# A change to a kernel

A Trainium2 kernel in raw Bass. Each change is traced through the code before it is run; then its result is given, and at the end why.

## The inputs

From the reference program:

~~~python
kernel_name = 'mk_sandwich_d1_jaxref_r4_f94bd4'
~~~

The reference program's inputs, by name, type and shape:

~~~text
L0_attn_hidden_states: float32 [4, 1024, 256]
L0_attn_Wq: float32 [256, 256]
L0_attn_Wk: float32 [256, 256]
L0_attn_Wv: float32 [256, 256]
L0_attn_Wb: float32 [4, 256]
L0_attn_conv_q: float32 [256, 4]
L0_attn_conv_k: float32 [256, 4]
L0_attn_conv_v: float32 [256, 4]
L0_attn_fir_s: float32 [4, 64, 3]
L0_attn_fir_m: float32 [4, 64, 15]
L0_attn_fir_l: float32 [4, 64, 63]
L0_attn_gate_w: float32 [4, 5, 256]
L0_attn_gate_b: float32 [4, 5]
L0_attn_log_temp: float32 [4, 1]
L0_attn_eps_param: float32 [4, 1]
L0_attn_norm_w: float32 [64]
L0_attn_Wo: float32 [256, 256]
L0_ffn_W_r: float32 [256, 256]
L0_ffn_W_k: float32 [256, 256]
L0_ffn_W_v: float32 [256, 256]
L0_ffn_mu_r: float32 [256]
L0_ffn_mu_k: float32 [256]
~~~

## The kernel

This version passes the check below. Parts that the changes do not touch are left out, as marked.

~~~python
from contextlib import ExitStack
import concourse.bass as bass
from concourse import mybir
F32 = mybir.dt.float32
ALU = mybir.AluOpType
ACT = mybir.ActivationFunctionType
AX = mybir.AxisListType.X
P = 128
B, L, D, H = 4, 1024, 256, 4
DK = D // H
C = 64
N = L // C
HALVES = D // P
PAIRS = H // 2
U = PAIRS * B
G4 = B
BLK = B * N
TAPS = 4
PAD = TAPS - 1
LP = L + PAD
NG = 6
# ... lines 22 to 27 left out
HALF = C // 2
# ... lines 29 to 31 left out
TILES = D // 4
# ... lines 33 to 35 left out
FG = D // GC
EPS, L2EPS = 1e-5, 1e-6
G_SHIFTED, G_STEPS = 5, 11
C_R, C_ID, C_UP, C_ONE = 0, 64, 192, 256
NONE = 4
NCONST = C_ONE + NONE
NSMALL = 3 * HALVES * TAPS + 2 * HALVES + 1 + PAIRS * 5 + 2 * PAIRS
def build(nc, x, out, wgate, consts, smalls, wq, wk, wv, wo, wr, wfk, wfv, fl, fms):
    ctx = ExitStack()
    with ctx:
        def sb(name, shape):
            return ctx.enter_context(nc.sbuf_tensor(name, shape, F32))
# ... lines 48 to 54 stand in the diff
        cst = sb("cst", [P, NCONST])
        ident = cst[:, C_ID:C_ID + P]
        rstack = cst[:, C_R:C_R + C]
# ... lines 58 to 64 stand in the diff
        norm_w = small[:, 28:29]
        gb = small[:, 29:39].rearrange("p (r g) -> p r g", r=PAIRS)
        inv_temp = small[:, 39:41]
        mix_eps = small[:, 41:43]
        neg_half = sb("neg_half", [P, U])
        powers = sb("powers", [P, 2, U])
        mix_scale = sb("mix_scale", [P, PAIRS])
# ... lines 72 to 77 stand in the diff
        vwin = arena[:, 0:A_V].rearrange("p (c w) -> p c w", w=BLK)
        toep = arena[:, A_V:A_V + A_T].rearrange("p (i f c t) -> p i f c t", i=2, f=NF, c=GC)
        def carve(whole, at, *shape):
            n = 1
            for k in shape:
                n *= k
            view = whole[:, at[0]:at[0] + n]
            at[0] += n
            if len(shape) == 2:
                return view.rearrange("p (a b) -> p a b", b=shape[1])
            if len(shape) == 3:
                return view.rearrange("p (a b c) -> p a b c", b=shape[1], c=shape[2])
            return view
        M_TILES = L // P
# ... lines 92 to 102 stand in the diff
        G_blk, Y_blk, Y_tok, W_u = carve(seq, sc, HALF, HALF), carve(seq, sc, HALF, HALF), carve(seq, sc, 2 * U, C), carve(seq, sc, 2 * U, C)
        G_off, Q_off = carve(seq, sc, 2 * U, HALF), carve(seq, sc, U, HALF)
        prod = carve(seq, sc, HALF * HALF // 4)
        ssel = carve(seq, sc, RING, 2, U)
        beta_at = sc[0]
        beta_T = carve(seq, sc, PAIRS, P)
        beta_blk = carve(seq, sc, GROUPS, HALF)
        d2_blk = carve(seq, sc, 1, HALF)
        sf = [0]
        fprod = carve(seq, sf, 2 * FPAIRS, 2 * ROW)
        fsum = carve(seq, sf, 2 * FPAIRS, P)
        fgate = carve(seq, sf, PAIRS, 2 * ROW)
# ... lines 115 to 118 left out
        stats_a = sb("stats_a", [P, M_TILES, 6])
        mv_a = sb("mv_a", [P, M_TILES, 2])
        ve_a = sb("ve_a", [P, M_TILES])
        rs_a = sb("rs_a", [P, M_TILES])
        cva = sb("cva", [P, 2, 256])
        ac = [0]
        def take(*shape):
            return carve(arena, ac, *shape)
        kq, atT = take(RING * U, 2, C), take(RING * U, C)
        xwin, cv, sq, G_tok = take(2 * HALVES, B, C + PAD), take(4, B, C), take(2 * U, C), take(2 * U, C)
        v_c, vp, S, rest, ut, ov, o1, o2, osq, o_n, oT, k_tok = (take(U, DK) for _ in range(12))
        x_in, t1, xn2, th, f2, t3, y_out = (take(2, D) for _ in range(7))
        rk = take(2, U)
        qs, oms, ro = (take(1, U) for _ in range(3))
        xf = take(HALVES, B, C + 1)
# ... lines 134 to 136 left out
        kq5 = kq.rearrange("p (s u) i t -> p s u i t", s=RING)
        atT4 = atT.rearrange("p (s u) t -> p s u t", s=RING)
# ... lines 139 to 147 stand in the diff
            "beta_mm", "beta_T", "beta_out", "beta_in",
            "state_zero", "window_even_in", "window_odd_in", "v_in", "x_in", *(f"{k}_{x}" for k in ("proj", "tap", "conv", "silu", "square") for x in KQ),
# ... lines 150 to 155 left out
        block = ctx.enter_context(nc.Block())
        x4 = x.rearrange("b (n t) c -> b n t c", t=C)
# ... lines 158 to 164 stand in the diff
            return n % RING
        def group_first(n):
# ... lines 167 to 174 left out
        def units(ap, k=C):
            return ap.rearrange("p (u k) -> p u k", k=k)
# ... lines 177 to 213 stand in the diff
            def window_in(m):
                if m >= N:
# ... lines 216 to 219 left out
                for hf in range(HALVES):
                    sp.dma_start(xwin4[:, m % 2, hf], xnT_dram[:, hf, :, C * m:C * m + C + PAD]).then_inc(
                        s["window_odd_in" if m % 2 else "window_even_in"], 16)
# ... lines 223 to 229 stand in the diff
                    for j in range(2):
                        sp.dma_start(x_in[HH[bb], j, :], x4[2 * j + bb, n]).then_inc(s["x_in"], 16)
            def rows_out(n):
                sp.wait_ge(s["y_out"], n + 1)
                for bb in range(2):
                    for j in range(2):
                        sp.dma_start(out4[2 * j + bb, n], y_out[HH[bb], j, :]).then_inc(s["stored"], 16)
# ... lines 237 to 241 left out
            def blocks_in(g):
# ... lines 243 to 245 left out
                for i in range(GROUP):
                    m = GROUP * g + i
                    for half in range(2):
                        for hh in range(2):
                            at_ = 32 * i + 16 * half + 8 * hh
                            first = m * P * U * C + hh * C * U * C + half * (HALF * U * C + HALF)
                            src = bass.AP(g_dram.tensor, g_dram.offset + first, [[C, U], [U * C, HALF], [1, HALF]])
                            sp.dma_start(G_blk[at_:at_ + U], src).then_inc(s["g_blk_in"], 16)
# ... lines 254 to 256 left out
            def solved_in(n):
# ... lines 258 to 263 left out
                for hh in range(2):
                    rows = slice(C * hh, C * hh + HALF)
                    src = bass.AP(g_dram.tensor, g_dram.offset + n * P * U * C + hh * C * U * C + HALF,
                                  [[U * C, HALF], [C, U], [1, HALF]])
                    sp.dma_start(G_off4[rows, n % 2], src).then_inc(landed, 16)
                    for half in range(2):
                        rows = slice(C * hh + HALF * half, C * hh + HALF * half + HALF)
                        first = g * P * HALF * HALF + (32 * i + 16 * half + 8 * hh) * HALF * HALF
                        src = bass.AP(y_dram.tensor, y_dram.offset + first, [[HALF, HALF], [HALF * HALF, U], [1, HALF]])
                        sp.dma_start(Y_tok4[rows, n % 2, :, HALF * half:HALF * half + HALF], src).then_inc(landed, 16)
            sp.wait_ge(s["beta_T"], PAIRS)
            for pr in range(PAIRS):
                for q in range(4):
                    hh, half = divmod(q, 2)
                    dst = bass.AP(beta_dram.tensor, beta_dram.offset + HALF * (16 * half + 8 * hh + G4 * pr),
                                  [[HALF, B], [HALF * P // GROUP, N], [1, HALF]])
                    sp.dma_start(dst, beta_T[0:BLK, pr, HALF * q:HALF * q + HALF]).then_inc(s["beta_out"], 16)
            sp.wait_ge(s["beta_out"], 16 * 4 * PAIRS)
# ... lines 282 to 289 stand in the diff
            values_in(0)
            rows_in(0)
            def chunk_step(n):
                m = n + LEAD
                if 0 <= n and n + 2 <= N:
                    values_in(n + 1)
                if m < N:
# ... lines 297 to 300 left out
                if 0 <= n + 2 < N and n + 2 >= 0:
# ... lines 302 to 306 left out
                if 0 <= n and n + 1 < N:
                    rows_in(n + 1)
            for n in range(-LEAD, N + 1):
                chunk_step(n)
            sp.wait_ge(s["stored"], 64 * N)
        @block.gpsimd
        def _(pool):
# ... lines 314 to 329 stand in the diff
                pool.wait_ge(s["fir_prod"], 2 * h + 2)
                if h >= FPAIRS:
# ... lines 332 to 342 left out
            def row_gate(g, n):
                return gates[:, g, :, :].rearrange("p r (b n) -> p (r b) n", n=N)[:, :, bass.ds(n, 1)]
            def norms(n):
# ... lines 346 to 348 left out
                pool.tensor_tensor(rk, ssel[:, slot_of(n)], powers[:, :, :], ALU.pow).then_inc(s["norms"], 1)
                pool.wait_ge(s["norms"], 2 * n + 1)
                pool.wait_ge(s["o1"], n)
# ... lines 352 to 364 stand in the diff
                pool.wait_ge(s["ov"], 2 * n + 1)
                ov4 = ov.rearrange("p u (d o) -> p u d o", o=1)
                pool.tensor_tensor(ov4, ov4, local, ALU.add).then_inc(s["ov"], 1)
            STEPS = HALF - 1
# ... lines 369 to 377 left out
            def solve_column(g, j):
                rows, cols = HALF - 1 - j, j + 1
                done = 2 * STEPS * g + 2 * j
# ... lines 381 to 386 left out
                if j:
                    pool.wait_ge(s["solve"], done)
                pool.tensor_tensor(part, below, above, ALU.mult).then_inc(s["solve"], 1)
                pool.wait_ge(s["solve"], done + 1)
                last = pool.tensor_tensor(into, into, part, ALU.add)
                last.then_inc(s["solve"], 1)
                if j == STEPS - 1:
                    pool.wait_ge(s["solve"], done + 2)
                    pool.nop().then_inc(s["solved"], 1)
            def power(n, src_sem, per, dst_sem, dst, src, k):
                pool.wait_ge(s[src_sem], n * per + per)
                pool.tensor_tensor(dst, src, half8 if k == U else neg_half[:, 0:k], ALU.pow).then_inc(s[dst_sem], 1)
# ... lines 399 to 418 left out
            def chunk_step(n):
# ... lines 420 to 423 left out
                if now:
                    power(n, "oms", 2, "ro", ro, oms, U)
# ... lines 426 to 438 left out
                    power(n, "st2", 3, "r2", rs[:, 1], ve[:, 1], 2)
            for n in range(-LEAD, N + 1):
# ... lines 441 to 456 stand in the diff
                act.wait_ge(s["a_vT"], b * 8 + (i - 1 if i >= 2 else 0))
                act.activation(cva[:, i % 2, :], bank[2 + i % 2][:, PAD:PAD + 256], ACT.Copy,
# ... lines 459 to 465 stand in the diff
                act.wait_ge(s["a_win"], b * 8 + i + 1)
                act.activation(vwin[:, P * (i % 2):P * (i % 2) + P, bass.ds(b * N + 4 * (i // 2), 4)],
# ... lines 468 to 508 stand in the diff
            act.wait_ge(s["beta_mm"], 1)
            for pr in range(PAIRS):
                act.activation(beta_T[0:BLK, pr, :], bank[6 + pr][0:BLK, 2 * ROW:2 * ROW + P], ACT.Copy).then_inc(s["beta_T"], 1)
            for m in range(TILES // 4):
                act.wait_ge(s["fir_turn"], 4 * m + 4)
                act.activation(fir[:, 8 * (m % 8):8 * (m % 8) + 8, m // 8, :],
                               bank[4 + m % 2][:, :].rearrange("p (d w) -> p d w", w=BLK), ACT.Copy).then_inc(s["fir_out"], 1)
            act.wait_ge(s["fir_mm"], TILES)
            def tap(m, t):
                act.wait_ge(s["proj_" + KQ[t]], m + 1)
                act.wait_ge(s["silu_" + KQ[t]], m)
                act.activation(cv[:, t], bank[t % 2][:, 0:B * (C + PAD)].rearrange("p (b t) -> p b t", b=B)[:, :, PAD:],
                               ACT.Copy, scale=conv_w[:, 1 - t // 2, t % 2, PAD:PAD + 1]).then_inc(s["tap_" + KQ[t]], 1)
            def silu(m, t):
                kind, g = t // 2, t % 2
# ... lines 524 to 526 left out
                act.activation(kq5[:, slot_of(m), grp(g), kind, :], cv[:, t], ACT.Silu).then_inc(s["silu_" + KQ[t]], 1)
            def square(m, t):
                kind, g = t // 2, t % 2
                act.wait_ge(s["silu_" + KQ[t]], m + 1)
                act.wait_ge(s["sumsq_" + "kq"[kind]], m)
                act.activation(sq[:, U * kind + G4 * g:U * kind + G4 * g + G4, :], kq5[:, slot_of(m), grp(g), kind, :],
                               ACT.Square).then_inc(s["square_" + KQ[t]], 1)
            def gram_out(m, g):
# ... lines 535 to 538 left out
                act.activation(G_tok4[:, m % 2, grp(g), :], units(bank[2][:, :], P)[:, :, 0:C], ACT.Copy).then_inc(s[f"g_tok_{g}"], 1)
            def ktok_out(n):
                act.wait_ge(s["ktr"], n + 1)
                act.wait_ge(s["state"], n)
                act.activation(k_tok, units(bank[0][:, :]), ACT.Copy).then_inc(s["ktok"], 1)
            def off_out(n):
                act.wait_ge(s["off_a"], n + 1)
                act.wait_ge(s["off_b"], n)
                act.activation(Q_off, bank[3][:, 0:U * HALF].rearrange("p (u k) -> p u k", k=HALF), ACT.Copy).then_inc(s["q_off"], 1)
            def u_out(n):
                act.wait_ge(s["umm"], n * 1 + 1)
                act.activation(ut, units(bank[4][:, :]), ACT.Copy).then_inc(s["ut"], 1)
            def state_out(n):
                act.wait_ge(s["state"], n * 1 + 1)
                act.wait_ge(s["omm"], n * 1 + 1)
                act.activation(S, units(bank[7][:, :]), ACT.Copy).then_inc(s["S"], 1)
# ... lines 555 to 557 left out
            def oT_out(n):
                act.wait_ge(s["oT_mm"], n * 1 + 1)
                act.activation(oT, units(bank[4][:, :]), ACT.Copy, scale=norm_w[:, 0:1]).then_inc(s["oT"], 1)
            def xf_out(n):
                act.wait_ge(s["xT"], n * 1 + 1)
                act.wait_ge(s["halo"], n * 1 + 1)
                for hf in range(HALVES):
                    act.activation(xf[:, hf, :, 1:], bank[4][:, 256 * hf:256 * hf + 256].rearrange("p (b t) -> p b t", b=B),
                                   ACT.Copy).then_inc(s["xf"], 1)
# ... lines 567 to 619 left out
                    gram_out(m, 1)
            for n in range(-LEAD, N + 1):
# ... lines 622 to 652 stand in the diff
                        nc.vector.scalar_tensor_tensor(cva[:, i, :], bank[2 + i][:, j:j + 256],
# ... lines 654 to 677 stand in the diff
                ins.then_inc(s["g_step"], 1)
                dve.wait_ge(s["g_step"], steps[0])
            mixing = gates[:, 0:5]
            mx4 = gmax[:, :, :].rearrange("p r (w o) -> p o r w", o=1).broadcast_to((P, 5, PAIRS, BLK))
            def gates_shifted():
                dve.wait_ge(s["a_gate_out"], 8 * B)
                dve.wait_ge(s["g_exp"], 1)
                then(nc.vector.tensor_scalar(mix_eps[:, :], mix_eps[:, :], 0.0, 0.2, ALU.max, ALU.min))
                then(nc.vector.tensor_scalar(mix_scale[:, :], mix_eps[:, :], -5.0, 1.0, ALU.mult, ALU.add))
                for g in range(5):
                    for pr in range(PAIRS):
                        last = nc.vector.tensor_scalar(gates[:, g, pr, :], gates[:, g, pr, :], gb[:, pr, g:g + 1],
                                                       inv_temp[:, pr:pr + 1], ALU.add, ALU.mult)
                then(last)
# ... lines 692 to 702 stand in the diff
            then(nc.vector.reciprocal(gmax[:, :, :], gmax[:, :, :]))
            for pr in range(PAIRS):
                last = nc.vector.tensor_scalar(gmax[:, pr, :], gmax[:, pr, :], mix_scale[:, pr:pr + 1], None, ALU.mult)
            then(last)
            then(nc.vector.tensor_tensor(mixing, mixing, mx4, ALU.mult))
            for pr in range(PAIRS):
                last = nc.vector.tensor_scalar(mixing[:, :, pr, :], mixing[:, :, pr, :], mix_eps[:, pr:pr + 1], None, ALU.add)
# ... lines 710 to 719 stand in the diff
                if q >= 2 * FPAIRS:
                    dve.wait_ge(s["fir_sum"], (q - 2 * FPAIRS) // 2 + 1)
# ... lines 722 to 727 left out
            def per_row(ap, g=None):
                v = ap.rearrange("p a (u o) -> p (a u) o", o=1)
                return v.broadcast_to((P, U, C)) if g is None else v[:, grp(g)].broadcast_to((P, G4, C))
            def conv(n, t):
                ps = bank[t % 2][:, 0:B * (C + PAD)].rearrange("p (b t) -> p b t", b=B)
                for j in range(PAD):
# ... lines 734 to 775 left out
            def rest_in(n):
# ... lines 777 to 779 left out
                nc.vector.tensor_tensor(rest, vp, units(bank[4][:, :]), ALU.subtract).then_inc(s["rest"], 1)
            def o_scaled(n):
# ... lines 782 to 784 left out
                nc.vector.tensor_tensor(o1, units(bank[5][:, :]), per_row(qs), ALU.mult).then_inc(s["o1"], 1)
# ... lines 786 to 790 left out
            def o_meansq(n):
# ... lines 792 to 794 left out
                nc.vector.tensor_scalar(oms[:, 0], oms[:, 0], 1.0 / DK, EPS, ALU.mult, ALU.add).then_inc(s["oms"], 1)
# ... lines 796 to 798 left out
                nc.vector.tensor_tensor(o_n, o2, per_row(ro), ALU.mult).then_inc(s["on"], 1)
# ... lines 800 to 907 left out
            for n in range(-LEAD, N + 1):
                chunk_step(n)
        @block.tensor
# ... lines 911 to 974 stand in the diff
                    pe.wait_ge(s["toep_odd_in" if g % 2 else "toep_even_in"], 32 * (g // 2 + 1))
                if q >= 4:
                    pe.wait_ge(s["fir_prod"], q - 3)
                out_ = bank[q % 4][:, 0:2 * ROW].rearrange("p (f w) -> p f w", f=NF)
                for hh in range(2):
                    for i in range(2):
                        d = 2 * dp + i
                        cin = (GC // 2) * hh + d % (GC // 2)
                        last = mm(out_[HH[i], :, 64 * hh:64 * hh + C], vwin[:, P * pr + 64 * hh + d, :],
                                  toep[:, g % 2, :, cin, :], start=True, stop=True)
                last.then_inc(s["fir_mm"], 1)
            def fir_turn(q):
# ... lines 987 to 989 left out
                nc.tensor.transpose(bank[4 + q // 4 % 2][:, P * (q % 4):P * (q % 4) + P], fsum[:, q % (2 * FPAIRS), :],
                                    ident).then_inc(s["fir_turn"], 1)
            def fir_gates(pr):
# ... lines 993 to 997 left out
            def beta_turn():
                for pr in range(PAIRS):
                    pe.wait_ge(s["fgate"], pr + 1)
                    last = mm(bank[6 + pr][0:BLK, 2 * ROW:2 * ROW + P], gates[:, 5, pr, :], ident, start=True, stop=True)
# ... lines 1002 to 1014 left out
            pe.wait_ge(s["fir_prod"], TILES)
# ... lines 1016 to 1021 stand in the diff
            def proj(m, kind, g):
                if kind == 0:
# ... lines 1024 to 1031 left out
                for kh in range(HALVES):
                    last = mm(bank[g][:, 0:B * (C + PAD)], w["kq"[kind]][:, kh, P * g:P * g + P],
                              xwin4[:, m % 2, kh], start=(kh == 0), stop=(kh == 1))
                last.then_inc(s["proj_" + KQ[2 * kind + g]], 1)
            def sumsq(m, kind):
                for x in KQ[2 * kind:2 * kind + 2]:
                    pe.wait_ge(s["square_" + x], m + 1)
                pe.wait_ge(s["conv_q1"], 3 * m + 3)
                for u in range(U):
# ... lines 1041 to 1043 left out
                last.then_inc(s["sumsq_" + "kq"[kind]], 1)
            def k_turn(n):
                pe.wait_ge(s["silu_k0"], n + 1)
                pe.wait_ge(s["silu_k1"], n + 1)
                pe.wait_ge(s["conv_q0"], 3 * min(n - 1 + LEAD, N - 1) + 3)
# ... lines 1049 to 1126 left out
            def y_rows(n):
                pe.wait_ge(s["oT"], n + 1)
                pe.wait_ge(s["rl"], n)
                tokens(oT.rearrange("p (r b) t -> p r (b t)", r=PAIRS), w["o"], bank[5]).then_inc(s["ymm"], 1)
            def x_turn(n):
                pe.wait_ge(s["xn2"], n + 1)
                pe.wait_ge(s["ut"], min(n + 2, N))
# ... lines 1134 to 1139 left out
            def ffn_k(n):
                pe.wait_ge(s["mix_k"], 2 * n + 2)
                pe.wait_ge(s["t1"], n + 1)
                pe.wait_ge(s["o1"], min(n + 2, N))
# ... lines 1144 to 1152 left out
            def ffn_v(n):
                pe.wait_ge(s["ka"], n * 1 + 1)
                pe.wait_ge(s["th"], n * 1 + 1)
                tokens(ka, w["fv"], bank[6]).then_inc(s["vmm"], 1)
# ... lines 1157 to 1198 left out
def constants():
# ... lines 1200 to 1203 left out
    c[:, C_ID:C_ID + P] = np.eye(P)
# ... lines 1205 to 1208 left out
def kernel(**inputs):
    import numpy as np
    import concourse.bacc as bacc
    from concourse.bass_utils import run_bass_kernel_spmd
    g = {k[3:]: np.asarray(v) for k, v in inputs.items()}
    order = np.arange(D).reshape(PAIRS, 2, 2 * C // GC, GC // 2).transpose(0, 2, 1, 3).reshape(D)
    def padded(f):
        taps = f.reshape(D, -1)[order].T
        rows = np.zeros((ROWS, D), f.dtype)
        rows[P - taps.shape[0]:P] = taps
        at = np.arange(P)[:, None] + np.arange(C - 1, -1, -1)
        return rows.reshape(ROWS, FG, GC)[at].transpose(2, 0, 3, 1)
    def per_head(v):
# ... lines 1222 to 1228 stand in the diff
        "smalls": np.concatenate([
            *(g[k].reshape(HALVES, P, TAPS).transpose(1, 0, 2).reshape(P, -1) for k in ("attn_conv_q", "attn_conv_k", "attn_conv_v")),
            *(g[k].reshape(HALVES, P).T for k in ("ffn_mu_r", "ffn_mu_k")),
            np.tile(g["attn_norm_w"], 2)[:, None],
            *(per_head(g[k]) for k in ("attn_gate_b", "attn_log_temp", "attn_eps_param"))], axis=1),
        "fl": padded(g["attn_fir_l"]),
        "fms": np.stack([padded(g["attn_fir_m"]), padded(g["attn_fir_s"])], axis=2)[:, MS0:],
    }
    arrays = {k: np.ascontiguousarray(v) for k, v in arrays.items()}
    nc = bacc.Bacc("TRN2", target_bir_lowering=False, num_devices=1)
    a = {k: nc.dram_tensor(k, v.shape, F32, kind="ExternalInput").ap() for k, v in arrays.items()}
    out = nc.dram_tensor("out", (B, L, D), F32, kind="ExternalOutput").ap()
    build(nc, a["x"], out, *(a[k] for k in (
        "wgate", "consts", "smalls", "wq", "wk", "wv", "wo", "wr", "wfk", "wfv", "fl", "fms")))
    r = run_bass_kernel_spmd(nc, [arrays], core_ids=[0])
    return r.results[0]["out"]
~~~

## The check

Each version is built for the chip and then run in the instruction-level simulator with its race detector on. The run must end, and the outputs must be finite and agree with the reference within bounds. A version can fail by a data race, a semaphore race, a deadlock, NaN or inf, wrong values, a read of memory that it has not written, or a refusal by the build. The simulator fills memory that was never written with NaN and refuses most reads of bytes that still belong to an earlier tile.

## Change 1, to the kernel above

~~~diff
--- before.py
+++ after.py
@@ -48,7 +48,7 @@
         def sem(name):
             return ctx.enter_context(nc.semaphore(name))
         xnT_dram = nc.dram_tensor("xnT_scratch", (P, HALVES, B, LP), F32, kind="Internal").ap()
-        v_dram = nc.dram_tensor("v_scratch", (N, P, U, DK), F32, kind="Internal").ap()
+        v_dram = nc.dram_tensor("v_scratch", (N, C, PAIRS, B, P), F32, kind="Internal").ap()
         g_dram = nc.dram_tensor("gram_scratch", (N, P, U * C), F32, kind="Internal").ap()
         y_dram = nc.dram_tensor("solved_scratch", (GROUPS, P, HALF * HALF), F32, kind="Internal").ap()
         beta_dram = nc.dram_tensor("beta_scratch", (GROUPS, P, HALF), F32, kind="Internal").ap()
@@ -58,7 +58,7 @@
         up = cst[:, C_UP:C_UP + C]
         ones = cst[:, C_ONE:C_ONE + NONE]
         w = {k: sb("w_" + k, [P, HALVES, D]) for k in ("q", "k", "v", "o", "r", "fk", "fv")}
-        w_gate = sb("w_gate", [P, HALVES, H * NG])
+        w_gate = sb("w_gate", [P, HALVES, 32])
         small = sb("small", [P, NSMALL])
         conv_w = small[:, 0:24].rearrange("p (i h k) -> p i h k", i=3, h=HALVES)
         mu = small[:, 24:28].rearrange("p (i h) -> p i h", i=2)
@@ -72,6 +72,7 @@
         gates = sb("gates", [P, NG, PAIRS, BLK])
         gmax = sb("gmax", [P, PAIRS, BLK])
         fir = sb("fir", [P, DK, PAIRS, BLK])
+        fir_flat = fir.rearrange("p d r w -> p (d r w)")
         A_V = BLK * D
         A_T = 2 * NF * C * GC
         arena = sb("arena", [P, A_V + A_T])
@@ -92,11 +93,13 @@
         SA = 2 * M_TILES * D + HALVES * LP + HALVES * (C + L) + N * PAIRS * DK
         seq = sb("seq", [P, SA])
         sa = [0]
-        xa = carve(seq, sa, M_TILES, D)
+        sx = [0]
+        xa2 = [carve(seq, sa, M_TILES, D), carve(fir_flat, sx, M_TILES, D)]
         xna = carve(seq, sa, M_TILES, D)
-        xnT = carve(seq, sa, HALVES, LP)
+        xnT2 = [carve(seq, sa, HALVES, LP), carve(fir_flat, sx, HALVES, LP)]
         vT = carve(seq, sa, HALVES, C + L)
-        vb = carve(seq, sa, N, PAIRS, DK)
+        vb2 = [carve(seq, sa, N // 2, PAIRS, P), carve(fir_flat, sx, N // 2, PAIRS, P)]
+        gT = carve(fir_flat, sx, 2 * P)
         sc = [0]
         dx, xr, xk, rl, ka = (carve(seq, sc, HALVES, B * C) for _ in range(5))
         x1 = carve(seq, sc, 2, 2, D)
@@ -139,9 +142,9 @@
         xwin4 = xwin.rearrange("p (s h) b t -> p s h b t", s=2)
         bank = [ctx.enter_context(nc.psum_tensor(f"bank{i}", [P, 512], F32)) for i in range(8)]
         s = {n: sem(n) for n in (
-            "consts_in", "weights_in", "half_set", "pads_set",
-            "xa_in", "a_stats", "a_rs", "a_normed", "a_xT", "a_xT_out", "a_xT_stored", "a_proj",
-            "a_tap", "a_conv", "a_vT", "a_win", "a_win_out", "a_vb", "a_vb_stored", "a_gate",
+            "consts_in", "wv_in", "small_in", "wgate_in", "weights_in", "half_set", "pads_set",
+            "xa_even_first_in", "xa_even_last_in", "xa_odd_first_in", "xa_odd_last_in", "a_stats", "a_rs", "a_normed", "a_xT", "a_xT_out", "xT_even_stored", "xT_odd_stored", "a_proj",
+            "a_tap", "a_conv", "a_vT", "a_win", "a_win_out", "a_vb", "vb_even_stored", "vb_odd_stored", "a_gate", "a_gT", "a_gturn",
             "a_gate_out",
             "g_step", "g_exp",
             "toep_zero", "toep_even_in", "toep_odd_in", "fir_mm", "fir_prod", "fir_add", "fir_sum", "fir_turn", "fir_out", "fgate_mm", "fgate",
@@ -158,7 +161,9 @@
         out4 = out.rearrange("b (n t) c -> b n t c", t=C)
         UPPER = [slice(0, 32), slice(64, 96)]
         HH = [slice(0, 64), slice(64, 128)]
-        N_W = 7 + 1 + 1
+        N_W = 6
+        def rows_in_sem(b, h):
+            return s[("xa_odd_" if b % 2 else "xa_even_") + ("last_in" if h else "first_in")]
         def grp(g):
             return slice(G4 * g, G4 * g + G4)
         def slot_of(n):
@@ -177,37 +182,44 @@
         @block.sync
         def _(sp):
             xam = [x[b].rearrange("(m p) c -> p m c", p=P) for b in range(B)]
-            sp.dma_start(xa, xam[0]).then_inc(s["xa_in"], 16)
+            def rows_of(b, h):
+                if b >= 2:
+                    sp.wait_ge(s["a_normed"], 8 * (b - 2) + 4 * h + 4)
+                sp.dma_start(xa2[b % 2][:, 4 * h:4 * h + 4], xam[b][:, 4 * h:4 * h + 4]).then_inc(rows_in_sem(b, h), 16)
+            rows_of(0, 0)
             sp.dma_start(cst[:, :], consts).then_inc(s["consts_in"], 16)
-            for key, src in (("v", wv), ("q", wq), ("k", wk), ("o", wo), ("r", wr), ("fk", wfk), ("fv", wfv)):
+            rows_of(0, 1)
+            sp.dma_start(w["v"][:, :, :], wv.rearrange("(h p) d -> p h d", p=P)).then_inc(s["wv_in"], 16)
+            sp.dma_start(small[:, :], smalls).then_inc(s["small_in"], 16)
+            sp.dma_start(w_gate[:, :, :], wgate.rearrange("(h p) d -> p h d", p=P)).then_inc(s["wgate_in"], 16)
+            rows_of(1, 0)
+            rows_of(1, 1)
+            for key, src in (("q", wq), ("k", wk), ("o", wo), ("r", wr), ("fk", wfk), ("fv", wfv)):
                 sp.dma_start(w[key][:, :, :], src.rearrange("(h p) d -> p h d", p=P)).then_inc(s["weights_in"], 16)
-            sp.dma_start(w_gate[:, :, :], wgate.rearrange("(h p) d -> p h d", p=P)).then_inc(s["weights_in"], 16)
-            sp.dma_start(small[:, :], smalls).then_inc(s["weights_in"], 16)
             def load(g):
                 landed = s["toep_odd_in" if g % 2 else "toep_even_in"]
                 sp.dma_start(toep[:, g % 2, 0], fl[g]).then_inc(landed, 16)
                 sp.dma_start(toep[MS0:P, g % 2, 1:3], fms[g]).then_inc(landed, 16)
-            x_flat = x.rearrange("b (m p) c -> p b m c", p=P)
-            v_dst = v_dram.rearrange("n p (r b) d -> p r b n d", b=B)
-            sp.wait_ge(s["toep_zero"], 1)
-            load(0)
-            load(1)
+            v_dst = v_dram.rearrange("(n two) t r b k -> two t r b n k", two=2)
             def xT_store(b):
                 sp.wait_ge(s["a_xT_out"], b * 4 + 4)
-                sp.dma_start(xnT_dram[:, :, b, :], xnT).then_inc(s["a_xT_stored"], 16)
+                sp.dma_start(xnT_dram[:, :, b, :], xnT2[b % 2]).then_inc(s["xT_odd_stored" if b % 2 else "xT_even_stored"], 16)
             def v_store(b):
-                sp.wait_ge(s["a_vb"], b * 16 + 16)
+                sp.wait_ge(s["a_vb"], b * 8 + 8)
                 for pr in range(PAIRS):
-                    sp.dma_start(v_dst[:, pr, b], vb[:, :, pr, :]).then_inc(s["a_vb_stored"], 16)
-            def sequence(b):
+                    for par in range(2):
+                        sp.dma_start(v_dst[par][:, pr, b], vb2[b % 2][HH[par], :, pr, :]).then_inc(
+                            s["vb_odd_stored" if b % 2 else "vb_even_stored"], 16)
+            for b in range(B):
                 xT_store(b)
-                sp.wait_ge(s["a_normed"], b * 8 + 8)
-                sp.dma_start(xa, x_flat[:, b + 1]).then_inc(s["xa_in"], 16)
+                if b + 2 < B:
+                    rows_of(b + 2, 0)
+                    rows_of(b + 2, 1)
                 v_store(b)
-            for b in range(B - 1):
-                sequence(b)
-            xT_store(B - 1)
-            v_store(B - 1)
+                if b == 0:
+                    sp.wait_ge(s["toep_zero"], 1)
+                    load(0)
+                    load(1)
             for g in range(2, FG):
                 sp.wait_ge(s["fir_mm"], (g - 1) * PER)
                 load(g)
@@ -223,7 +235,8 @@
             def values_in(n):
                 sp.wait_ge(s["vp"], n)
                 sp.wait_ge(s["ov"], 2 * n)
-                sp.dma_start(v_c, v_dram[n]).then_inc(s["v_in"], 16)
+                for hh in range(2):
+                    sp.dma_start(v_c[HH[hh]], v_dram[n][:, :, :, HH[hh]].rearrange("t r b d -> t (r b) d")).then_inc(s["v_in"], 16)
             def rows_in(n):
                 sp.wait_ge(s["x1"], n)
                 for bb in range(2):
@@ -282,8 +295,9 @@
             sp.dma_start(beta_blk, bass.AP(beta_dram.tensor, beta_dram.offset, [[HALF, P], [HALF * P, GROUPS], [1, HALF]])).then_inc(
                 s["beta_in"], 16)
             sp.wait_ge(s["fir_mm"], TILES)
-            sp.wait_ge(s["a_xT_stored"], 16 * B)
-            sp.wait_ge(s["a_vb_stored"], 32 * B)
+            for par in ("even", "odd"):
+                sp.wait_ge(s[f"xT_{par}_stored"], 16 * 2)
+                sp.wait_ge(s[f"vb_{par}_stored"], 64 * 2)
             window_in(0)
             window_in(1)
             sp.wait_ge(s["fir_out"], TILES // 4)
@@ -314,16 +328,18 @@
             pool.memset(neg_half[:, :], -0.5).then_inc(s["half_set"], 1)
             pool.memset(powers[:, 0], 0.5).then_inc(s["half_set"], 1)
             pool.memset(powers[:, 1], -0.5).then_inc(s["half_set"], 1)
-            pool.memset(xnT[:, :, 0:PAD], 0.0).then_inc(s["pads_set"], 1)
+            for i in range(2):
+                pool.memset(xnT2[i][:, :, 0:PAD], 0.0).then_inc(s["pads_set"], 1)
             pool.memset(vT[:, :, 0:C], 0.0).then_inc(s["pads_set"], 1)
             pool.memset(arena[:, A_V:A_V + A_T], 0.0).then_inc(s["toep_zero"], 1)
             half8 = neg_half[:, 0:U].rearrange("p (a u) -> p a u", a=1)
             pool.wait_ge(s["half_set"], 3)
-            def sequence(b):
-                pool.wait_ge(s["a_stats"], b * 3 + 3)
-                pool.tensor_tensor(rs_a[:, :], ve_a[:, :], neg_half[:, 0:M_TILES], ALU.pow).then_inc(s["a_rs"], 1)
+            def a_power(b, h):
+                pool.wait_ge(s["a_stats"], 6 * b + 3 * h + 3)
+                pool.tensor_tensor(rs_a[:, 4 * h:4 * h + 4], ve_a[:, 4 * h:4 * h + 4], neg_half[:, 0:4], ALU.pow).then_inc(s["a_rs"], 1)
             for b in range(B):
-                sequence(b)
+                for h in range(2):
+                    a_power(b, h)
             for h in range(TILES // 2):
                 pair = slice(2 * (h % FPAIRS), 2 * (h % FPAIRS) + 2)
                 parts = fprod[:, pair, :].rearrange("p q (f w) -> p q f w", f=NF)
@@ -352,13 +368,13 @@
                 pool.tensor_tensor(qs.rearrange("p a (u o) -> p (a u) o", o=1), row_gate(3, n),
                                    rk[:, 1].rearrange("p (u o) -> p u o", o=1), ALU.mult).then_inc(s["norms"], 1)
             def values(n):
-                pool.wait_ge(s["v_in"], 16 * n + 16)
+                pool.wait_ge(s["v_in"], 32 * n + 32)
                 pool.wait_ge(s["norms"], 2 * n + 1)
                 pool.wait_ge(s["rest"], n)
                 pool.tensor_tensor(vp, v_c, rk[:, 0].rearrange("p (u o) -> p u o", o=1).broadcast_to((P, U, DK)),
                                    ALU.mult).then_inc(s["vp"], 1)
             def direct(n):
-                pool.wait_ge(s["v_in"], 16 * n + 16)
+                pool.wait_ge(s["v_in"], 32 * n + 32)
                 local = fir[:, :, :, :].rearrange("p d r (b n) -> p (r b) d n", n=N)[:, :, :, n:n + 1]
                 pool.wait_ge(s["o2"], n)
                 pool.tensor_tensor(ov, v_c, row_gate(4, n).broadcast_to((P, U, DK)), ALU.mult).then_inc(s["ov"], 1)
@@ -441,16 +457,16 @@
                 chunk_step(n)
         @block.scalar
         def _(act):
-            act.wait_ge(s["weights_in"], 16 * N_W)
-            act.wait_ge(s["pads_set"], 2)
+            act.wait_ge(s["small_in"], 16)
+            act.wait_ge(s["pads_set"], 3)
             act.activation(inv_temp[:, :], inv_temp[:, :], ACT.Exp, scale=-1.0).then_inc(s["g_exp"], 1)
             def a_xT_out(b, q):
                 act.wait_ge(s["a_xT"], b * 4 + q + 1)
-                if q == 0:
-                    act.wait_ge(s["a_proj"], b * 8)
-                    act.wait_ge(s["a_gate"], b * 1)
-                    act.wait_ge(s["a_xT_stored"], b * 16)
-                act.activation(xnT[:, :, PAD + 256 * q:PAD + 256 * q + 256],
+                if q == 0 and b >= 2:
+                    act.wait_ge(s["a_proj"], (b - 1) * 8)
+                    act.wait_ge(s["a_gate"], b - 1)
+                    act.wait_ge(s["xT_odd_stored" if b % 2 else "xT_even_stored"], 16 * (b // 2))
+                act.activation(xnT2[b % 2][:, :, PAD + 256 * q:PAD + 256 * q + 256],
                                bank[q % 2][:, :].rearrange("p (h t) -> p h t", h=HALVES), ACT.Copy).then_inc(s["a_xT_out"], 1)
             def a_tap(b, i):
                 act.wait_ge(s["a_proj"], b * 8 + i + 1)
@@ -459,7 +475,8 @@
                                scale=conv_w[:, 2, i % 2, PAD:PAD + 1]).then_inc(s["a_tap"], 1)
             def a_silu(b, i):
                 act.wait_ge(s["a_conv"], b * 24 + 6 * (i // 2) + 5 + i % 2)
-                act.wait_ge(s["a_win"], b * 8)
+                if b:
+                    act.wait_ge(s["a_win"], (b - 1) * 8 + min(2 * (i // 2) + 4, 8))
                 act.activation(vT[:, i % 2, C + 256 * (i // 2):C + 256 * (i // 2) + 256], cva[:, i % 2, :],
                                ACT.Silu).then_inc(s["a_vT"], 1)
             def a_win_out(b, i):
@@ -468,41 +485,70 @@
                                bank[4 + i % 2][:, :].rearrange("p (k c) -> p c k", k=4), ACT.Copy).then_inc(s["a_win_out"], 1)
             def a_vb(b, i):
                 q, pr = i // 2, i % 2
-                act.wait_ge(s["a_vb_stored"], b * 32)
+                if b >= 2:
+                    act.wait_ge(s["vb_odd_stored" if b % 2 else "vb_even_stored"], 64 * (b // 2))
                 act.wait_ge(s["a_win"], b * 8 + i + 1)
-                for hh in range(2):
-                    act.activation(vb[HH[hh], 4 * q:4 * q + 4, pr, :], units(bank[4 + pr][64:128, :], P)[:, :, HH[hh]],
-                                   ACT.Copy).then_inc(s["a_vb"], 1)
-            def gates_exp():
+                act.activation(vb2[b % 2][:, 2 * q:2 * q + 2, pr, :],
+                               bank[4 + pr][:, :].rearrange("p (n two c) -> p n two c", two=2, c=P)[:, :, 1, :], ACT.Copy).then_inc(s["a_vb"], 1)
+            def a_gT_out(b):
+                act.wait_ge(s["a_gate"], b + 1)
+                act.wait_ge(s["a_gturn"], b)
+                act.activation(gT, bank[6][:, 0:2 * P], ACT.Copy).then_inc(s["a_gT"], 1)
+            def gates_exponent():
                 act.wait_ge(s["a_gate_out"], 8 * B)
                 act.activation(gates[:, 5], gates[:, 5], ACT.Tanh, scale=0.5).then_inc(s["g_exp"], 1)
                 act.wait_ge(s["g_step"], G_SHIFTED)
                 act.activation(gates[:, 0:5], gates[:, 0:5], ACT.Exp).then_inc(s["g_exp"], 1)
+            def gates_exp(b):
+                if b == B - 1:
+                    gates_exponent()
             def sequence(b):
-                a_xT_out(b, 0)
-                a_xT_out(b, 1)
-                for q in range(4):
-                    a_tap(b, 2 * q)
-                    a_tap(b, 2 * q + 1)
-                    if q < 2:
-                        a_xT_out(b, q + 2)
-                    a_silu(b, 2 * q)
-                    a_silu(b, 2 * q + 1)
-                    if b == B - 1 and q == 3:
-                        gates_exp()
-                    if q >= 1:
-                        for i in (2 * q - 2, 2 * q - 1):
-                            a_win_out(b, i)
-                            a_vb(b, i)
-                for i in (6, 7):
-                    a_win_out(b, i)
-                    a_vb(b, i)
+                if 0 <= b < B:
+                    a_xT_out(b, 0)
+                    a_xT_out(b, 1)
+                    a_tap(b, 0)
+                    a_tap(b, 1)
+                    a_xT_out(b, 2)
+                    a_silu(b, 0)
+                    a_silu(b, 1)
+                    a_tap(b, 2)
+                    a_tap(b, 3)
+                    a_xT_out(b, 3)
+                    a_silu(b, 2)
+                    a_silu(b, 3)
+                    a_win_out(b, 0)
+                    a_vb(b, 0)
+                    a_win_out(b, 1)
+                    a_vb(b, 1)
+                    a_tap(b, 4)
+                    a_tap(b, 5)
+                    a_gT_out(b)
+                    a_silu(b, 4)
+                    a_silu(b, 5)
+                    a_win_out(b, 2)
+                    a_vb(b, 2)
+                    a_win_out(b, 3)
+                    a_vb(b, 3)
+                    a_tap(b, 6)
+                    a_tap(b, 7)
+                    gates_exp(b)
+                    a_silu(b, 6)
+                    a_silu(b, 7)
+                    a_win_out(b, 4)
+                    a_vb(b, 4)
+                    a_win_out(b, 5)
+                    a_vb(b, 5)
+                    a_win_out(b, 6)
+                    a_vb(b, 6)
+                    a_win_out(b, 7)
+                    a_vb(b, 7)
             for b in range(B):
                 sequence(b)
             act.wait_ge(s["a_win"], 8 * B)
-            act.wait_ge(s["a_gate"], B)
-            act.wait_ge(s["a_xT_stored"], 16 * B)
-            act.wait_ge(s["a_vb_stored"], 32 * B)
+            act.wait_ge(s["a_gturn"], B)
+            for par in ("even", "odd"):
+                act.wait_ge(s[f"xT_{par}_stored"], 16 * 2)
+                act.wait_ge(s[f"vb_{par}_stored"], 64 * 2)
             for pr in range(PAIRS):
                 act.wait_ge(s["fgate_mm"], pr + 1)
                 act.activation(fgate[:, pr, :], bank[6 + pr][:, 0:2 * ROW], ACT.Copy).then_inc(s["fgate"], 1)
@@ -622,31 +668,34 @@
                 chunk_step(n)
         @block.vector
         def _(dve):
-            dve.wait_ge(s["weights_in"], 16 * N_W)
-            dve.wait_ge(s["consts_in"], 16)
-            def a_row_stats(b):
-                dve.wait_ge(s["xa_in"], b * 16 + 16)
-                dve.wait_ge(s["a_normed"], b * 8)
-                for m in range(M_TILES):
-                    last = nc.vector.bn_stats(stats_a[:, m, :], xa[:, m, :])
+            def a_row_stats(b, h):
+                tiles = range(4 * h, 4 * h + 4)
+                done = 6 * b + 3 * h
+                dve.wait_ge(rows_in_sem(b, h), 16 * (b // 2) + 16)
+                if b:
+                    dve.wait_ge(s["a_normed"], 8 * (b - 1) + 4 * h + 4)
+                for m in tiles:
+                    last = nc.vector.bn_stats(stats_a[:, m, :], xa2[b % 2][:, m, :])
                 last.then_inc(s["a_stats"], 1)
-                dve.wait_ge(s["a_stats"], b * 3 + 1)
-                for m in range(M_TILES):
+                dve.wait_ge(s["a_stats"], done + 1)
+                for m in tiles:
                     last = nc.vector.bn_aggr(mv_a[:, m, :], stats_a[:, m, :])
                 last.then_inc(s["a_stats"], 1)
-                dve.wait_ge(s["a_stats"], b * 3 + 2)
-                nc.vector.tensor_scalar(ve_a[:, :].rearrange("p (m o) -> p m o", o=1), mv_a[:, :, 1:2], EPS, None,
+                dve.wait_ge(s["a_stats"], done + 2)
+                nc.vector.tensor_scalar(ve_a[:, 4 * h:4 * h + 4].rearrange("p (m o) -> p m o", o=1), mv_a[:, 4 * h:4 * h + 4, 1:2], EPS, None,
                                         ALU.add).then_inc(s["a_stats"], 1)
-            def a_norm(b):
-                dve.wait_ge(s["a_rs"], b * 1 + 1)
-                dve.wait_ge(s["a_xT"], b * 4)
-                for m in range(M_TILES):
-                    nc.vector.tensor_scalar(xna[:, m, :], xa[:, m, :], mv_a[:, m, 0:1], rs_a[:, m:m + 1],
+            def a_norm(b, q):
+                dve.wait_ge(s["a_rs"], 2 * b + q // 2 + 1)
+                if b:
+                    dve.wait_ge(s["a_xT"], 4 * (b - 1) + q + 1)
+                for m in (2 * q, 2 * q + 1):
+                    nc.vector.tensor_scalar(xna[:, m, :], xa2[b % 2][:, m, :], mv_a[:, m, 0:1], rs_a[:, m:m + 1],
                                             ALU.subtract, ALU.mult).then_inc(s["a_normed"], 1)
             def a_conv(b, q):
                 for j in range(PAD):
                     for i in range(2):
                         if j == 0:
+                            dve.wait_ge(s["small_in"], 16)
                             dve.wait_ge(s["a_tap"], b * 8 + 2 * q + i + 1)
                         else:
                             dve.wait_ge(s["a_conv"], b * 24 + 6 * q + 2 * (j - 1) + i + 1)
@@ -654,24 +703,36 @@
                                                        conv_w[:, 2, i, j:j + 1], cva[:, i, :],
                                                        ALU.mult, ALU.add).then_inc(s["a_conv"], 1)
             def a_gates(b):
-                dve.wait_ge(s["a_gate"], b * 1 + 1)
-                dst = gates.rearrange("p g r (b m two) -> p b g r m two", b=B, two=2)
+                dve.wait_ge(s["a_gturn"], b + 1)
+                dst = gates.rearrange("p g r (b j k two) -> p b g r j k two", b=B, two=2, k=2)
                 for par in range(2):
-                    src = bank[6][HH[par], 0:M_TILES * H * NG].rearrange("p (m h g) -> p h g m", h=H, g=NG)
+                    src = bank[6][HH[par], 2 * P:4 * P].rearrange("p (k j x) -> p x j k", k=2, x=32)
                     for hh in range(2):
                         for pr in range(PAIRS):
-                            nc.vector.tensor_copy(dst[HH[hh], b, :, pr, :, par], src[:, 2 * pr + hh]).then_inc(s["a_gate_out"], 1)
-            def sequence(b, more):
-                for q in range(4):
-                    a_conv(b, q)
-                    if more and q == 2:
-                        a_row_stats(b + 1)
-                    if q == 2:
-                        a_gates(b)
-                        if not more:
-                            gates_shifted()
-                    if more and q == 3:
-                        a_norm(b + 1)
+                            h = 2 * pr + hh
+                            nc.vector.tensor_copy(dst[HH[hh], b, :, pr, :, :, par], src[:, NG * h:NG * h + NG]).then_inc(s["a_gate_out"], 1)
+            def gates_shift(b):
+                if b == B - 1:
+                    gates_shifted()
+            def sequence(b):
+                if 0 <= b < B:
+                    a_conv(b, 0)
+                    a_conv(b, 1)
+                if 0 <= b + 1 < B:
+                    a_row_stats(b + 1, 0)
+                if 0 <= b < B:
+                    a_conv(b, 2)
+                if 0 <= b + 1 < B:
+                    a_row_stats(b + 1, 1)
+                if 0 <= b < B:
+                    a_gates(b)
+                    gates_shift(b)
+                    a_conv(b, 3)
+                if 0 <= b + 1 < B:
+                    a_norm(b + 1, 0)
+                    a_norm(b + 1, 1)
+                    a_norm(b + 1, 2)
+                    a_norm(b + 1, 3)
             steps = [0]
             def then(ins):
                 steps[0] += 1
@@ -692,11 +753,8 @@
                 then(nc.vector.tensor_reduce(gmax[:, :, :], mixing.rearrange("p g r w -> p r w g"), AX, ALU.max))
                 then(nc.vector.tensor_tensor(mixing, mixing, mx4, ALU.subtract))
                 assert steps[0] == G_SHIFTED
-            a_row_stats(0)
-            a_norm(0)
-            for b in range(B - 1):
-                sequence(b, True)
-            sequence(B - 1, False)
+            for b in range(-1, B):
+                sequence(b)
             dve.wait_ge(s["a_gate_out"], 8 * B)
             dve.wait_ge(s["g_exp"], 3)
             then(nc.vector.tensor_reduce(gmax[:, :, :], mixing.rearrange("p g r w -> p r w g"), AX, ALU.add))
@@ -710,10 +768,12 @@
             then(last)
             then(nc.vector.tensor_scalar(gates[:, 5], gates[:, 5], 0.5, 0.5, ALU.mult, ALU.add))
             assert steps[0] == G_STEPS
+            dve.wait_ge(s["consts_in"], 16)
             dve.wait_ge(s["a_win"], 8 * B)
             dve.wait_ge(s["a_gate"], B)
-            dve.wait_ge(s["a_xT_stored"], 16 * B)
-            dve.wait_ge(s["a_vb_stored"], 32 * B)
+            for par in ("even", "odd"):
+                dve.wait_ge(s[f"xT_{par}_stored"], 16 * 2)
+                dve.wait_ge(s[f"vb_{par}_stored"], 64 * 2)
             dve.wait_ge(s["fgate"], PAIRS)
             for q in range(TILES):
                 dve.wait_ge(s["fir_mm"], q + 1)
@@ -911,64 +971,76 @@
         def _(pe):
             mm = nc.tensor.matmul
             pe.wait_ge(s["consts_in"], 16)
-            pe.wait_ge(s["weights_in"], 16 * N_W)
             def a_xT(b, q):
                 pe.wait_ge(s["a_normed"], b * 8 + 2 * q + 2)
-                pe.wait_ge(s["a_xT_out"], b * 4 + (q - 1 if q >= 1 else 0))
+                if 4 * b + q >= 2:
+                    pe.wait_ge(s["a_xT_out"], b * 4 + q - 1)
                 for hf in range(HALVES):
                     for k in range(2):
                         last = nc.tensor.transpose(bank[q % 2][:, 256 * hf + P * k:256 * hf + P * k + P],
                                                    xna[:, 2 * q + k, P * hf:P * hf + P], ident)
                 last.then_inc(s["a_xT"], 1)
             def a_proj(b, q):
+                pe.wait_ge(s["wv_in"], 16)
                 pe.wait_ge(s["a_xT_out"], b * 4 + q + 1)
                 for oh in range(2):
-                    i = 2 * q + oh
-                    pe.wait_ge(s["a_conv"], b * 24 + (6 * (q - 1) + 5 + oh if i >= 2 else 0))
+                    if b or q:
+                        pe.wait_ge(s["a_conv"], b * 24 + 6 * (q - 1) + 5 + oh)
                     for kh in range(HALVES):
                         last = mm(bank[2 + oh][:, 0:PAD + 256], w["v"][:, kh, P * oh:P * oh + P],
-                                  xnT[:, kh, 256 * q:256 * q + 256 + PAD], start=(kh == 0), stop=(kh == 1))
+                                  xnT2[b % 2][:, kh, 256 * q:256 * q + 256 + PAD], start=(kh == 0), stop=(kh == 1))
                     last.then_inc(s["a_proj"], 1)
             def a_win(b, i):
                 q, pr = i // 2, i % 2
                 pe.wait_ge(s["a_vT"], b * 8 + i + 1)
-                pe.wait_ge(s["a_win_out"], b * 8 + (i - 1 if i >= 2 else 0))
-                pe.wait_ge(s["a_vb"], b * 16 + (2 * (i - 1) if i >= 2 else 0))
+                if 8 * b + i >= 2:
+                    pe.wait_ge(s["a_win_out"], b * 8 + i - 1)
+                    pe.wait_ge(s["a_vb"], b * 8 + i - 1)
                 for k in range(4):
                     at_ = C * (4 * q + k)
                     last = nc.tensor.transpose(bank[4 + pr][:, P * k:P * k + P], vT[:, pr, at_:at_ + P], ident)
                 last.then_inc(s["a_win"], 1)
             def a_gate(b):
-                pe.wait_ge(s["a_gate_out"], b * 8)
-                for m in range(M_TILES):
-                    for kh in range(HALVES):
-                        last = mm(bank[6][:, H * NG * m:H * NG * (m + 1)], xnT[:, kh, PAD + P * m:PAD + P * m + P],
-                                  w_gate[:, kh, :], start=(kh == 0), stop=(kh == 1))
+                pe.wait_ge(s["wgate_in"], 16)
+                pe.wait_ge(s["a_xT_out"], b * 4 + 4)
+                if b:
+                    pe.wait_ge(s["a_gate_out"], 8 * b)
+                for kh in range(HALVES):
+                    for j in range(4):
+                        last = mm(bank[6][32 * j:32 * j + 32, 0:2 * P], w_gate[:, kh, :],
+                                  xnT2[b % 2][:, kh, PAD + 256 * j:PAD + 256 * j + 256], start=(kh == 0), stop=(kh == 1))
                 last.then_inc(s["a_gate"], 1)
+            def a_gate_turn(b):
+                pe.wait_ge(s["a_gT"], b + 1)
+                for k in range(2):
+                    last = nc.tensor.transpose(bank[6][:, 2 * P + P * k:2 * P + P * k + P], gT[:, P * k:P * k + P], ident)
+                last.then_inc(s["a_gturn"], 1)
             def sequence(b):
-                a_xT(b, 0)
-                a_xT(b, 1)
-                a_proj(b, 0)
-                a_xT(b, 2)
-                a_proj(b, 1)
-                a_win(b, 0)
-                a_win(b, 1)
-                a_xT(b, 3)
-                a_proj(b, 2)
-                a_win(b, 2)
-                a_win(b, 3)
-                a_gate(b)
-                a_proj(b, 3)
-                a_win(b, 4)
-                a_win(b, 5)
-                a_win(b, 6)
-                a_win(b, 7)
+                if 0 <= b < B:
+                    a_xT(b, 0)
+                    a_xT(b, 1)
+                    a_proj(b, 0)
+                    a_xT(b, 2)
+                    a_proj(b, 1)
+                    a_win(b, 0)
+                    a_win(b, 1)
+                    a_xT(b, 3)
+                    a_proj(b, 2)
+                    a_gate(b)
+                    a_win(b, 2)
+                    a_win(b, 3)
+                    a_gate_turn(b)
+                    a_proj(b, 3)
+                    a_win(b, 4)
+                    a_win(b, 5)
+                    a_win(b, 6)
+                    a_win(b, 7)
             for b in range(B):
                 sequence(b)
             pe.wait_ge(s["a_win_out"], 8 * B)
             pe.wait_ge(s["a_gate_out"], 8 * B)
             pe.wait_ge(s["a_conv"], 24 * B)
-            pe.wait_ge(s["a_vb"], 16 * B)
+            pe.wait_ge(s["a_vb"], 8 * B)
             def fir_tile(q):
                 g, pr, dp = q // PER, q // (TILES // 2), q % (TILES // 2)
                 if q % PER == 0:
@@ -1016,6 +1088,7 @@
             pe.wait_ge(s["fir_out"], TILES // 4)
             pe.wait_ge(s["state_zero"], 1)
             pe.wait_ge(s["beta_T"], PAIRS)
+            pe.wait_ge(s["weights_in"], 16 * N_W)
             for z in (7, 3):
                 for hf in range(HALVES):
                     mm(bank[z][:, 256 * hf:256 * hf + 256], ident, xf[:, 0, 0:B, 0:C], start=True, stop=True)
@@ -1222,7 +1295,7 @@
         return np.repeat(v.reshape(PAIRS, 2, -1).transpose(1, 0, 2).reshape(2, -1), C, axis=0)
     arrays = {
         "x": g["attn_hidden_states"],
-        "wgate": np.concatenate([g["attn_gate_w"], g["attn_Wb"][:, None, :]], axis=1).reshape(H * NG, D).T,
+        "wgate": np.pad(np.concatenate([g["attn_gate_w"], g["attn_Wb"][:, None, :]], axis=1).reshape(H * NG, D).T, ((0, 0), (0, 32 - H * NG))),
         "consts": constants(),
         "wq": g["attn_Wq"].T, "wk": g["attn_Wk"].T, "wv": g["attn_Wv"].T, "wo": g["attn_Wo"].T,
         "wr": g["ffn_W_r"].T, "wfk": g["ffn_W_k"].T, "wfv": g["ffn_W_v"].T,
~~~

### Trace

1. Hunks in order.
   - `v_dram` becomes (N, C, PAIRS, B, P), and `w_gate` is widened to 32 columns.
   - `fir_flat` is a flat view of `fir`. `xa2`, `xnT2`, `vb2` each get a second copy there, plus `gT`.
   - Semaphores are split by parity and half, and `a_gT`, `a_gturn` are new. N_W is 6.
   - SP loads rows by halves, stores v in 4 DMAs per batch, and issues `load(0)`, `load(1)` after `v_store(0)`.
   - `values_in` becomes two DMAs, so `v_in` steps by 32.
   - Pool adds a pad memset and does `a_power` per half.
   - ScalarE has new waits, a one-instruction `a_vb`, `a_gT_out`, and a flat order.
   - VectorE has statistics by half, `a_norm` by quarter, and a new `a_gates`.
   - TensorE has a transposed gate projection in `bank[6]`, `a_gate_turn`, and a late `weights_in` wait.
   - The host pads `wgate` to 32.

2. Do the carves fit? `fir` holds 64·2·64 = 8192 floats. `fir_flat` takes 8·256 + 2·1027 + 8·2·128 + 256 = 2048 + 2054 + 2048 + 256 = 6406. In `seq`, `vb2[0]` takes 2048, equal to the old 16·2·64. `w_gate` grows 64 bytes per partition. All fit.

3. Are the aliases on `fir` dead before `fir_out` writes? ScalarE writes `fir` after waiting `a_win` 32, `a_gturn` 4, both `xT_*_stored` 32 and both `vb_*_stored` 128.
   - `gT` is last read by the turn.
   - `xnT2[1]` is last read by `a_proj(3,3)`, before the last `a_win`, and by `a_gate(3)` and the store.
   - `xa2[1]` is read by `a_norm(3)`, ahead of `a_xT(3)`.
   - The pad memset is covered by `pads_set` 3. Closed.

4. Row loads. Batch 2 half 0 waits `a_normed` 4 and half 1 waits 8; batch 3 waits 12 and 16. Each semaphore carries one DMA at a time: batch 0 gives 16 and batch 2 gives 32, and VectorE waits `16 * (b // 2) + 16`. The Trainium skill's DMA page warns about two in-flight DMAs sharing a semaphore. Here batch 2 is issued only after VectorE has passed the 16 and normalised, so a partial count cannot mix.

5. Statistics. Half h of batch b ends at `a_stats` 6b+3h+3: 3, 6, 9, ..., 24. Pool waits exactly those and `a_norm` waits `a_rs` 2b+1 for q 0,1 and 2b+2 for q 2,3. Could batch 1 overwrite `mv_a` or `ve_a` too early? `a_row_stats(1,0)` waits `a_normed` 4, so tiles 0..3 are consumed; those norms had already waited on Pool's read of `ve_a`. For `xna`, quarter q waits `a_xT` 4(b-1)+q+1, exactly the transpose that read it. Closed.

6. Transposes and projection.
   - `a_xT(1,0)` uses bank 0 and waits `a_xT_out` 3, the copy of q=2; `a_xT(1,1)` waits 4. Both are right.
   - `a_proj(1,0)` waits `a_conv` 24-6+5 = 23, or 24 for oh=1; these are the last taps of banks 2 and 3.
   - `a_xT_out(2,0)` waits `a_proj` 8, `a_gate` 1 and the even store 16, all readers of batch 0's copy; batch 3 waits 16, 2 and odd 16.

7. `vT` has one copy. `a_silu(b,i)` with q writes columns 64+256q to 320+256q. The previous batch's readers are windows q and q+1, whose last count is 2q+4, capped at 8. The wait `(b - 1) * 8 + min(2 * (i // 2) + 4, 8)` matches.

8. v layout. Bank 4+pr block k holds in rows 64..127 chunk 4q+k and in rows 0..63 the chunk before. Blocks k=1,3 therefore hold chunks 4q, 4q+1 and 4q+2, 4q+3 by half. `a_vb` selects `two`=1, giving `vb2[HH[par], 2q+n]` = chunk 4q+2n+par. `v_dst[par]` stores n to chunk 2n+par; shapes are [64, 8, 128] on both sides. `values_in` puts columns HH[hh] on partitions HH[hh], u = (r b); r stride 512 is four b strides of 128, so the grouping is legal. This is the former layout.

9. v counts. `a_vb` is 8 per batch; `a_win(1,0)` waits 7, the last use of bank 4. Four stores give 64 per batch, and batches 2, 3 wait 64 on their own parity. Two `v_in` DMAs give 32 per n; Pool waits `32 * n + 32`. The next pair is issued only after `vp` and `ov` for n, so increments do not mix. Other readers of `v_in` would lie in left-out lines; both printed waits are updated.

10. Gate projection. Stationary [128, 32], moving [128, 256], output `bank[6][32*j:32*j+32, 0:256]`. Start partitions are 0, 32, 64, 96, which the Trainium skill's TensorE page admits as column tiles. Are four groups open at once in one bank a fault, since kh is outermost? The PSUM page gives the zero region as bank × quadrant written; each j owns one quadrant, so its start clears nobody else's bits. All 128 rows of `gT` are written, the pad columns being host zeros.

11. Gate turn. `gT[32j+x, 128k+t]` is gate x of token 256j+128k+t. The turn places it at row t, column 256+128k+32j+x. The source view `(k j x)` and the destination `(b j k two)` with chunk 4j+2k+par agree, and `NG * h` matches the host order h*6+g. Shapes are [64, 6, 4, 2] on both sides. VectorE reads one PSUM input and writes SBUF.

12. Bank 6 ordering: gate write, ScalarE read after `a_gate`, turn after `a_gT`, VectorE read after `a_gturn`, next gate after `a_gate_out` 8b. No two engines meet there. `gT` is rewritten after `a_gturn` b. The turns' clearing of bits harms nothing, since the kh groups in columns 0:256 were already closed.

13. Is there a cycle? TensorE runs a_proj(b,2), a_gate, a_win 2,3, a_gate_turn, a_proj(b,3). ScalarE reaches `a_gT_out` after taps 4,5, which need a_proj(b,2) and silus 2,3; windows 2,3 need silus 2,3 and vb 0,1, all earlier on ScalarE. VectorE does `a_conv(b,2)` before `a_gates`, and a_proj(b,3) needs that conv. For b=3, `gates_exponent` comes after taps 6,7; it needs `a_gates(3)` and the five shift steps, neither depending on silu 6. SP reaches rows for b+1 in iteration b-1, behind only `v_store(b-2)` and `xT_store(b-1)`. No cycle.

14. Loads split. `small` is waited for by ScalarE at its head and by VectorE before conv; `wv_in` and `wgate_in` before their matmuls; six other weights by `16 * N_W` before the chunk phase. VectorE's `consts_in` wait is later but before its FIR part.

15. Phase hand-over. Before writing the products over `seq`, VectorE waits `a_win`, `a_gate` and both stores. TensorE waits `a_vb` 32, equal to 8·4, and the copies from banks 0..3 precede those on ScalarE. The SP `toep` load still waits `toep_zero`.

16. Weighing: no count, shape or alias has failed. The riskiest access is the four-quadrant gate projection in bank 6, closed by the quadrant zero region and by `pe.wait_ge(s["a_gate_out"], 8 * b)`. Ten extra semaphores cannot be totalled from the printed names. The forecast is a pass.

Verdict before the run: it passes the check (chance of passing: 84 in 100).

### Result

The version passed the check.

## Why change 1 passed

A near version failed with a semaphore race:

~~~text
SemaphoreRace: DVE (I-3485) waits for semaphore $107 xa_first_in >= 16, which can be met by SP (I-52) (incremented it to 16) and also by SP (I-58) (incremented it to 32): on hardware the wait may pass after either.
~~~

From that version to this one:

~~~diff
--- before.py
+++ after.py
@@ -144,5 +144,5 @@
         s = {n: sem(n) for n in (
             "consts_in", "wv_in", "small_in", "wgate_in", "weights_in", "half_set", "pads_set",
-            "xa_first_in", "xa_last_in", "a_stats", "a_rs", "a_normed", "a_xT", "a_xT_out", "xT_even_stored", "xT_odd_stored", "a_proj",
+            "xa_even_first_in", "xa_even_last_in", "xa_odd_first_in", "xa_odd_last_in", "a_stats", "a_rs", "a_normed", "a_xT", "a_xT_out", "xT_even_stored", "xT_odd_stored", "a_proj",
             "a_tap", "a_conv", "a_vT", "a_win", "a_win_out", "a_vb", "vb_even_stored", "vb_odd_stored", "a_gate", "a_gT", "a_gturn",
             "a_gate_out",
@@ -163,4 +163,6 @@
         HH = [slice(0, 64), slice(64, 128)]
         N_W = 6
+        def rows_in_sem(b, h):
+            return s[("xa_odd_" if b % 2 else "xa_even_") + ("last_in" if h else "first_in")]
         def grp(g):
             return slice(G4 * g, G4 * g + G4)
@@ -184,5 +186,5 @@
                 if b >= 2:
                     sp.wait_ge(s["a_normed"], 8 * (b - 2) + 4 * h + 4)
-                sp.dma_start(xa2[b % 2][:, 4 * h:4 * h + 4], xam[b][:, 4 * h:4 * h + 4]).then_inc(s["xa_last_in" if h else "xa_first_in"], 16)
+                sp.dma_start(xa2[b % 2][:, 4 * h:4 * h + 4], xam[b][:, 4 * h:4 * h + 4]).then_inc(rows_in_sem(b, h), 16)
             rows_of(0, 0)
             sp.dma_start(cst[:, :], consts).then_inc(s["consts_in"], 16)
@@ -670,5 +672,5 @@
                 tiles = range(4 * h, 4 * h + 4)
                 done = 6 * b + 3 * h
-                dve.wait_ge(s["xa_last_in" if h else "xa_first_in"], b * 16 + 16)
+                dve.wait_ge(rows_in_sem(b, h), 16 * (b // 2) + 16)
                 if b:
                     dve.wait_ge(s["a_normed"], 8 * (b - 1) + 4 * h + 4)
~~~

The easiest place to break was the row loads. Each batch's x now arrives as two half DMAs, and batches 0 and 1 are both issued early: `rows_of(1, 0)` waits on nothing, because `rows_of` waits on `a_normed` only for `b >= 2`.

In the near version both first halves increment `xa_first_in`. VectorE's wait for 16 can then be met by either load, which is what the message says: SP I-52 "incremented it to 16" and SP I-58 "incremented it to 32". Likely these are the first halves of batches 0 and 1. Issue order on SP does not order their completion; the Trainium skill's DMA page states that completion is not FIFO per issuing engine, and that two DMAs in flight on one semaphore can fill each other's count.

The passing version takes the semaphore from `rows_in_sem(b, h)`, one per parity and half, and waits `16 * (b // 2) + 16`. Batch 2 reuses the even pair only after `sp.wait_ge(s["a_normed"], 8 * (b - 2) + 4 * h + 4)`, that is 4 or 8. VectorE's `a_norm` reaches those counts only after its own wait for 16. Each semaphore therefore has one load in flight. The rule comes from the message and the DMA page.

On a chip. No chip run of this version is shown, and a pass in the simulator leaves that open.

The trace in hindsight. The forecast was right. Step 4 decided it: it put one DMA at a time on each row semaphore and gave the `a_normed` thresholds 4, 8, 12 and 16, which recount correctly.

Step 9 puts two `v_in` DMAs on one semaphore, which holds, since the wait for `32 * n + 32` takes both. Step 13's "behind only" leaves out `sp.wait_ge(s["toep_zero"], 1)`, which SP passes after `v_store(0)` and so ahead of batch 3's rows; no wait is printed ahead of Pool's memset that meets it, so its finding of no cycle stands.

Step 2 recounts: 2048 + 2054 + 2048 + 256 = 6406 of 8192. Step 9 left other `v_in` readers to omitted lines, and step 16 left the semaphore total open; the pass settles both for the checker. The four-quadrant `bank[6]` projection also ran clean there.

To carry over. When a change prefetches a second load before the first is consumed, check that loads which are waited for separately do not share a semaphore while both are in flight, and that its reuse is ordered after the earlier wait or after the increments which that wait counted.
